# A change to a kernel

A Trainium2 kernel in raw Bass. Each change is traced through the code before it is run; then its result is given, and at the end why.

## The inputs

From the reference program:

~~~python
kernel_name = 'mk_decoder_postln_d2_seqx_r8_f0a696'
~~~

The reference program's inputs, by name, type and shape:

~~~text
x: float32 [2, 256, 256]
ctx_2048: float32 [2, 512, 256]
mask_BxS2_bk0: bool [2, 512]
L0_attn_W_qkv: float32 [768, 256]
L0_attn_W_out: float32 [256, 256]
L0_ffn_gate_w: float32 [8, 256]
L0_ffn_W: float32 [256, 256]
L0_ffn_atoms: float32 [64, 2048]
L0_ffn_expert_atom_weights: float32 [8, 64]
L0_ffn_importance: float32 [8, 2048]
L0_ffn_mask_idx: int32 [2048]
L1_attn_Wq: float32 [256, 256]
L1_attn_Wk: float32 [256, 256]
L1_attn_Wv: float32 [256, 256]
L1_attn_Wo: float32 [256, 256]
L1_xattn_Wq: float32 [256, 256]
L1_xattn_bq: float32 [256]
L1_xattn_Wkv: float32 [256, 512]
L1_xattn_bkv: float32 [512]
L1_xattn_Wp: float32 [256, 256]
L1_xattn_bp: float32 [256]
L1_ffn_w_gate: float32 [256, 64]
L1_ffn_w_shared_up: float32 [256, 128]
L1_ffn_w_shared_down: float32 [64, 256]
L1_ffn_w_up: float32 [64, 256, 64]
L1_ffn_w_down: float32 [64, 32, 256]
~~~

## The kernel

This version passes the check below. Parts that the changes do not touch are left out, as marked.

~~~python
import math
from contextlib import ExitStack
import numpy as np
import concourse.bass as bass
from concourse import mybir
from concourse.alu_op_type import AluOpType as ALU
ACT = mybir.ActivationFunctionType
AX = mybir.AxisListType
F32 = mybir.dt.float32
BF16 = mybir.dt.bfloat16
F16 = mybir.dt.float16
I32 = mybir.dt.int32
# ... lines 13 to 16 left out
P = 128
B, S, D = 2, 256, 256
N = B * S
TT = N // P
DC = D // P
# ... lines 22 to 31 left out
HX, DHX = 16, 16
PAIR = 2 * DHX
KW = 64
E1, HE, HS, TOPK, CAP = 64, 32, 64, 6, 128
EG = P // HE
NG = E1 // EG
# ... lines 38 to 43 left out
UP_PARTS = 8
# ... lines 45 to 47 left out
SHARE = ((2, 6), 9)
# ... lines 49 to 52 left out
def build(nc, t, out):
    with ExitStack() as ctx:
# ... lines 55 to 57 left out
        def sem(name):
            if name not in sems:
                sems[name] = ctx.enter_context(nc.semaphore(name))
            return sems[name]
        ps = ctx.enter_context(nc.psum_tensor("ps", [P, 8 * 512], F32))
        def bank(k, n=1):
            return ps[:, 512 * k:512 * (k + n)]
        x_tok = [sb("x_even", [P, TT, D]), sb("x_odd", [P, TT, D])]
        xT = [sb("xT_even", [P, DC, N]), sb("xT_odd", [P, DC, N])]
# ... lines 67 to 92 left out
        w_router1 = sb("w_router1", [P, DC, E1])
        w_su = sb("w_su", [P, DC, 2 * HS])
        w_sd = sb("w_sd", [HS, D])
        ident = sb("ident", [P, P])
# ... lines 97 to 112 left out
        def carve(where, at, shape, dt=F32, rows=P):
            words = math.prod(shape) * mybir.dt.size(dt) // 4
            assert at + words <= area[where].shape[1], (where, at, shape)
            v = area[where][0:rows, at:at + words]
# ... lines 117 to 141 left out
        atoms = carve("b", 0, [NS], rows=NA)
# ... lines 143 to 170 left out
        rzT1 = carve("b", 13 * N, [P], rows=H1)
# ... lines 172 to 185 left out
        pair_rows = sb("pair_rows", [HX, D])
        rzTx = sb("rzTx", [HX, P])
        attTx = sb("attTx", [P, 2, DC, P])
        kam, ksc, krs = tiny([KT, HX]), tiny([KT, HX]), tiny([KT, HX])
        vam, vsc, vrs, vup = tiny([DC]), tiny([DC]), tiny([DC]), tiny([DC])
        qam, qsc, qrs = tiny([TT, HX]), tiny([TT, HX]), tiny([TT, HX])
        mxx, nbx = tiny([TT * HX]), tiny([TT * HX])
        zx, rzx = tiny([TT, HX]), tiny([TT, HX])
        sx = carve("a", DC * E1 * 2 * HE, [3, B * M])
        pTx = [carve(where, at + k * KT * P // 2, [KT * P], I16)
               for where, at in (("a", DC * E1 * 2 * HE + 3 * B * M), ("b", 26 * N), ("b", 12 * N)) for k in range(2)]
        w_up = carve("a", 0, [DC, 2, E1 * HE])
        w_down = carve("a", DC * E1 * 2 * HE, [NG, D])
        gate1T = carve("b", 0, [N], rows=E1)
        silu = carve("b", N, [2, N])
        gated = carve("b", 18 * N, [AHEAD, N])
        gate_rows = carve("b", 24 * N, [4, N])
        gates_out = nc.dram_tensor("gates_out", (E1, N), F32).ap()
        hidden = carve("b", 5 * N, [2, N])
        shared = carve("b", 7 * N, [N], rows=HS)
        score1 = carve("b", 8 * N, [TT, E1])
        hot = carve("b", 8 * N + TT * E1, [TOPK, E1])
        picked = carve("b", 8 * N + TT * E1 + TOPK * E1, [TT, E1])
        picked_b = carve("b", 8 * N + 2 * TT * E1 + TOPK * E1, [TT, E1], BF16)
        gate1 = carve("b", 8 * N + 3 * TT * E1 + TOPK * E1, [TT, E1])
        base = 8 * N + 4 * TT * E1 + TOPK * E1
        silu_shared = carve("b", base + N, [N], rows=HS)
        top1, idx1, idx1f = tiny([TT, 8]), tiny([TT, 8], U32), tiny([TT, 8])
        sum1, rsum1 = tiny([TT]), tiny([TT])
        def proj(i):
            return bank(6 + i // 2)[:, D * (i % 2):D * (i % 2) + D]
# ... lines 217 to 223 stand in the diff
            return sum(by_scalar(k) == by_act for k in range(u))
        def turned_by_dma(eng, u):
            n = before5(u, False)
            eng.wait_ge(sem(f"turned_{n % PX}"), 16 * (n // PX + 1))
        def px_free(eng, u):
            if by_scalar(u):
                eng.wait_ge(sem("pTx_ps"), before5(u + 1, True))
            else:
                turned_by_dma(eng, u)
        def pTx_free(eng, u):
            if u >= PT:
                eng.wait_ge(sem("ox_ps"), (u - PT) // 2 + 1)
        def pTx_ready(eng, u):
            if by_scalar(u):
                eng.wait_ge(sem("pTx_act"), before5(u + 1, True))
            else:
                turned_by_dma(eng, u)
        items1 = [(i, c, hh, gp) for i in range(TT) for c in range(DC) for hh in range(1 + i % 2) for gp in range(2)]
        first1 = [next(n for n, x in enumerate(items1) if x[0] == i) for i in range(TT)] + [len(items1)]
        def blocks1(n):
            i, c, hh, gp = items1[n]
            nk = 1 + i % 2
            return [(j, b) for j in range(hh * HU // nk, (hh + 1) * HU // nk) for b in range(nk)]
        def scores1(n):
            return bank(2 * (n % 2), 2)
        block = ctx.enter_context(nc.Block())
        def linker(eng, name):
            count = [0]
            def link(ins):
                count[0] += 1
# ... lines 254 to 257 left out
        def _(sp):
# ... lines 259 to 261 left out
            load("xT", xT[0][:].rearrange("p c n -> p (c n)"), t["xT"])
# ... lines 263 to 276 left out
            load("x", x_tok[0][:], t["x"].rearrange("(i p) d -> p i d", p=P))
# ... lines 278 to 291 left out
            load("w_router1", w_router1[:], t["w_router1"].rearrange(two, p=P), of="stage6")
# ... lines 293 to 297 left out
            if STAGES >= 6:
                sp.wait_ge(sem("qTx_ps"), HX // 2)
                flat = w_up.rearrange("p c k h -> p (c k h)")
                part = DC * 2 * E1 * HE // UP_PARTS
                loaded = 0
                for u in range(TT * HX):
                    if not by_scalar(u):
# ... lines 305 to 309 left out
                    if u % 6 == 5 and loaded < UP_PARTS:
                        load("w_up", flat[:, loaded * part:(loaded + 1) * part], t["w_up"][:, loaded * part:(loaded + 1) * part])
                        loaded += 1
                sp.wait_ge(sem("px_ready"), TT * HX)
                sp.wait_ge(sem("ox_ps"), TT * HX // 2)
# ... lines 315 to 318 left out
                for g in range(NG):
                    if g >= 4:
                        sp.wait_ge(sem("hidden_ready"), g - 3)
                    rows = gates_out[EG * g:EG * (g + 1), :].unsqueeze(0).broadcast_to([HE, EG, N])
                    sp.dma_start(gate_rows[:, g % 4, :], rows).then_inc(sem(f"gate_rows_{g % 4}"), 16)
            for i in range(TT):
                sp.wait_ge(sem("x_ready"), nth(STAGES, i))
                sp.dma_start(out[i * P:(i + 1) * P, :], x_tok[STAGES % 2][:, i, :]).then_inc(sem("out_done"), 16)
            sp.wait_ge(sem("out_done"), 16 * TT)
        @block.gpsimd
        def _(pool):
# ... lines 330 to 336 left out
            link(pool.memset(ident[:], 0.0))
            pool.memset(keep_state[:, S:S + 1], 0.0)
            link(select(ident[:], [[-1, P]], 0, 1, ALU.not_equal, 1.0))
# ... lines 340 to 350 left out
            link(pool.memset(pair_rows[:], 1.0))
# ... lines 352 to 362 left out
            link(select(pair_rows[:], [[1, D]], 0, -DHX, ALU.is_ge, 0.0))
            link(select(pair_rows[:], [[-1, D]], DHX - 1, DHX, ALU.is_ge, 0.0))
# ... lines 365 to 370 left out
            def inverse_deviation(n, i):
                pool.wait_ge(sem("var_ready"), nth(n, i))
# ... lines 373 to 375 left out
            def earlier_or_self(g):
# ... lines 377 to 380 left out
                own = slice(GROUP * g, GROUP * (g + 1))
# ... lines 382 to 423 left out
            for n in range(1, STAGES + 1):
# ... lines 425 to 429 left out
                if n == 3:
                    pool.wait_ge(sem("x_ready"), nth(2, TT - 1))
# ... lines 432 to 436 left out
                if n == 5:
                    pool.wait_ge(sem("x_ready"), nth(4, TT - 1))
                    pool.memset(qTx, 0.0).then_inc(sem("qTx_cleared"), 1)
                    pool.wait_ge(sem("in_stage5"), 4 * 16)
                    pool.wait_ge(sem("xT_ps"), nth(4, TT - 1))
                    pool.tensor_tensor(out=x_tok[0][:], in0=x_tok[0][:], in1=bpx[:].unsqueeze(1).broadcast_to([P, TT, D]),
                                       op=ALU.add).then_inc(sem("bias_added"), 1)
                    for u in range(TT * HX):
                        pool.wait_ge(sem("maxx_ready"), u + 1)
# ... lines 446 to 456 left out
                if n == 3 and STAGES > 3:
                    pool.wait_ge(sem("x_ready"), nth(3, TT - 1))
# ... lines 459 to 461 left out
        def _(act):
# ... lines 463 to 472 left out
                               accum_out=later[:, j:j + 1]).then_inc(sem("same_act"), 1)
            def take_keys(k):
                act.wait_ge(sem("kx_ps"), k + 1)
                act.activation(kx[:, k, :], bank(k % 2)[:, 0:D], ACT.Copy).then_inc(sem("kx_out"), 1)
            chunk = iter(range(GROUP, SJ))
            for c in range(DC):
                for m, b in ((0, 0), (1, 2)):
                    act.wait_ge(sem("qkv_ps"), 3 * c + b + 1)
                    act.activation(exp_kq[c][:, m, :], bank(3 * c + b), ACT.Exp)
                    act.activation(relu_kq[c][:, m, :], bank(3 * c + b), ACT.Relu).then_inc(sem("exp_ready"), 1)
                    if (c, m) == (0, 0):
                        act.wait_ge(sem("mixT_ps"), 1)
                        act.activation(mixT, bank(7)[0:NA, 0:E0], ACT.Copy).then_inc(sem("mixT_ready"), 1)
                    if (c, m) != (1, 1):
                        same_entries(next(chunk))
                    if (c, m) == (1, 0):
                        act.wait_ge(sem("in_imp"), 16)
                        act.activation(imp, imp, ACT.Exp, scale=-1.0).then_inc(sem("imp_ready"), 1)
            same_entries(next(chunk))
            act.wait_ge(sem("in_keys"), 3 * 16)
            for v in range(DC * B):
                c, half = divmod(v, B)
                act.wait_ge(sem("vTx_ps"), v + 1)
                act.activation(vTx[:, c, half * M:(half + 1) * M], bank(6 + v % 2), ACT.Identity,
                               bias=bvx[:, c:c + 1]).then_inc(sem("vTx_ready"), 1)
                same_entries(next(chunk))
                if v % 2:
                    same_entries(next(chunk))
            for j in chunk:
                same_entries(j)
# ... lines 503 to 509 stand in the diff
            def stage2():
                for i in range(TT):
                    act.wait_ge(sem("nb2_ready"), i + 1)
                    act.activation(p2[:, i, :], s2[:, i, :], ACT.Exp, bias=nb2[:, i:i + 1], scale=1.0 / 16,
                                   accum_out=z2[:, i:i + 1]).then_inc(sem("p2_ready"), 1)
                    if i:
                        evac2(i - 1)
                evac2(TT - 1)
            def evac2(i):
                act.wait_ge(sem("pT2_ps"), i + 1)
                act.activation(pT2[:, i].rearrange("p k q -> p (k q)"), bank(4 + i % 2), ACT.Copy).then_inc(sem("pT2_ready"), 1)
            def take_kTx(k):
                act.wait_ge(sem("kTx_ps"), k + 1)
                act.activation(kTx[:, :, k * P:(k + 1) * P], bank(4 + k % 2).bitcast(BF16).rearrange("p (c t) -> p c t", c=HX // 2),
                               ACT.Copy).then_inc(sem("kTx_ready"), 1)
            def stage3():
                act.wait_ge(sem("gap0_ready"), 1)
                act.activation(exp0, gap0, ACT.Exp).then_inc(sem("exp0_ready"), 1)
                for k in range(EARLY, KT):
                    take_keys(k)
                for pair in range(E0 // 2):
                    for c in range(DC):
                        act.wait_ge(sem(f"deltas_{c}"), 16)
                        act.activation(delta[:, c, 2 * pair:2 * pair + 2, :],
                                       raw[:, c, :].rearrange("p (r e) -> p e r", e=E0)[:, 2 * pair:2 * pair + 2, :],
                                       ACT.Copy).then_inc(sem("delta_ready"), 1)
                for k in range(KT):
                    take_kTx(k)
            def stage4():
                for c in range(DC):
                    act.wait_ge(sem("qk1_ps"), 2 * c + 2)
                    act.wait_ge(sem("head_sel_ready"), 1)
                    for j in range(HU):
                        a = act.activation(kT1[:, c, j, :], bank(2 * c + 1), ACT.Copy, scale=head_sel[:, j:j + 1])
                    a.then_inc(sem("kT1_ready"), 1)
                for n, (i, c, hh, gp) in enumerate(items1):
                    nk = 1 + i % 2
                    act.wait_ge(sem("max1_ready"), n + 1)
                    if n >= 2:
                        act.wait_ge(sem("pT1_ps"), 2 * (n - 1))
                    heads = [(g, j) for g in (2 * gp, 2 * gp + 1) for j in range(hh * HU // nk, (hh + 1) * HU // nk)]
                    for x, (g, j) in enumerate(heads):
                        h = HU * (c * UC + g) + j
                        a = act.activation(p1[:, n % 2, x * nk * P:(x + 1) * nk * P], scores1(n)[:, x * nk * P:(x + 1) * nk * P],
                                           ACT.Exp, bias=nmx1[:, n % 2, x:x + 1], accum_out=z1[:, i, h:h + 1])
                        if x % (len(heads) // 2) == len(heads) // 2 - 1:
                            a.then_inc(sem("p1_ready"), 1)
            def stage5():
                act.wait_ge(sem("q_rounded"), 1)
                act.activation(qstack.rearrange("p i (h w) -> p (i h) w", w=KW)[:, :, 3 * DHX:KW],
                               qx.rearrange("p i (h d) -> p (i h) d", d=DHX), ACT.Copy).then_inc(sem("qstack_filled"), 1)
                act.wait_ge(sem("qTx_cleared"), 1)
                for c in range(HX // 2):
                    act.wait_ge(sem("qTx_ps"), c + 1)
                    act.activation(qTx[0:KW, c, 0, :], bank(6 + c % 2)[0:KW, 0:N // 2].bitcast(BF16), ACT.Copy).then_inc(sem("qTx_even"), 1)
                for u in range(TT * HX):
                    i, h = unit5(u)
                    act.wait_ge(sem("biasx_ready"), u + 1)
                    if u >= PX:
                        px_free(act, u - PX)
                    act.activation(px[:, u % PX, :], sx[:, u % 3, :], ACT.Exp, bias=nbx[:, u:u + 1],
                                   accum_out=zx[:, i, h:h + 1]).then_inc(sem("px_ready"), 1)
                    if u >= 2 and by_scalar(u - 2):
                        evac_px(u - 2)
                    if u % HX == 4 and i:
# ... lines 575 to 585 stand in the diff
                pTx_free(act, u)
                act.activation(pTx[u % PT], bank(4 + n % 2).bitcast(I16), ACT.Copy).then_inc(sem("pTx_act"), 1)
            def evac_sums(i):
                act.wait_ge(sem("ox_ps"), HX // 2 * (i + 1))
                if i >= 2:
                    act.wait_ge(sem("proj5"), i - 1)
                for c in range(DC):
                    a = act.activation(attTx[:, i % 2, c, :], bank(6 + i % 2)[:, c * P:(c + 1) * P], ACT.Copy,
                                       scale=vup[:, c:c + 1])
                a.then_inc(sem("sumsx_out"), 1)
            def evac_z(i):
                act.wait_ge(sem("rzTx_ps"), i + 1)
# ... lines 598 to 604 stand in the diff
                        act.wait_ge(sem("gated_ready"), g - 1)
                    act.activation(silu[:, g % 2, :], bank(g % 2), ACT.Silu).then_inc(sem("silu_ready"), 1)
                for g in range(4):
                    silu_of(g)
                act.wait_ge(sem("gate1T_ps"), 1)
                act.activation(gate1T, bank(5)[0:E1, :], ACT.Copy).then_inc(sem("gate1T_ready"), 1)
                silu_of(4)
                act.wait_ge(sem("shared_ps"), 1)
                act.activation(silu_shared, bank(4)[HS:2 * HS, :], ACT.Silu).then_inc(sem("silu_shared_ready"), 1)
                for g in range(5, NG):
                    silu_of(g)
            unit = [None, None, stage2, stage3, stage4, stage5, stage6]
            for n in range(1, STAGES + 1):
                if n > 1:
                    unit[n]()
                if n < STAGES:
                    to_xT(n)
        @block.tensor
        def _(pe):
            def dense(dst, lhsT, rhs, start=True, stop=True, **kw):
                for c in range(DC):
                    mm = pe.matmul(dst, lhsT(c), rhs(c), start=start and c == 0, stop=stop and c == DC - 1, **kw)
                return mm
            pe.wait_ge(sem("in_xT"), 16)
            for c in range(DC):
                pe.wait_ge(sem(f"in_w_qkv0_{c}"), 16)
                if c:
                    pe.wait_ge(sem("first_const_ready"), 1)
                    pe.wait_ge(sem("mix_ready"), 1)
                    pe.transpose(bank(7)[0:NA, 0:E0], mix, ident[0:E0, 0:E0]).then_inc(sem("mixT_ps"), 1)
                for k, m in enumerate((1, 2, 0)):
                    dense(bank(3 * c + k), lambda d: w_qkv0[c][:, d, m, :], lambda d: xT[0][:, d, :]).then_inc(sem("qkv_ps"), 1)
# ... lines 637 to 650 left out
                        pe.matmul(bank(3)[:, 3 * E0 * j:3 * E0 * (j + 1)], same[:, m, (j - m) * P:(j - m + 1) * P], w_parts[:, m, :],
                                  start=j == 0, stop=m == j, skip_group_check=True)
                pe.wait_ge(sem("tri_ready"), SJ // GROUP // 2 * (half + 1))
                for j in mine:
                    mm = pe.matmul(bank(3)[:, 3 * E0 * SJ + j:3 * E0 * SJ + j + 1], same_tri[:, j, :], ones_b[:, 0:1],
                                   start=False, stop=True, skip_group_check=True)
                mm.then_inc(sem("summed_ps"), 1)
            pe.wait_ge(sem("in_ctxT"), 16)
            pe.wait_ge(sem("in_keys"), 3 * 16)
            for v in range(DC * B):
                c, half = divmod(v, B)
                if v >= 2:
                    pe.wait_ge(sem("vTx_ready"), v - 1)
                dense(bank(6 + v % 2), lambda d: wkvx[:, d, D + c * P:D + (c + 1) * P],
                      lambda d: ctxT[:, d, half * M:(half + 1) * M]).then_inc(sem("vTx_ps"), 1)
                if v == 2:
                    sum_entries(0)
            pe.wait_ge(sem("exp_ready"), 1)
            pe.wait_ge(sem("phi_ready"), 1)
            def keys(k):
                if k >= 2:
                    pe.wait_ge(sem("kx_out"), k - 1)
                dense(bank(k % 2)[:, 0:D], lambda d: ctxT[:, d, k * P:(k + 1) * P], lambda d: wkvx[:, d, 0:D]).then_inc(sem("kx_ps"), 1)
            pe.wait_ge(sem("vTx_ready"), DC * B)
            pe.wait_ge(sem("in_w_out0"), 16)
            for c in range(DC):
                pe.wait_ge(sem("lin_ready"), c + 1)
                for i in range(TT):
                    mm = pe.matmul(proj(i), lin[:, c, i * P:(i + 1) * P], w_out0[:, c, :], start=c == 0 and i % 2 == 0,
                                   stop=c == DC - 1, skip_group_check=True)
                    if c == DC - 1:
# ... lines 682 to 688 stand in the diff
                        pe.wait_ge(sem("kTx_ready"), KT)
                    if i >= 2:
                        pe.wait_ge(sem("xT_ready"), nth(n, i - 2))
                    for c in range(DC):
                        mm = pe.transpose(bank(4 + i % 2)[:, c * P:(c + 1) * P], x_tok[n % 2][:, i, c * P:(c + 1) * P], ident[:])
                    mm.then_inc(sem("xT_ps"), 1)
            def tile_of(n, i):
                return lambda c: xT[n % 2][:, c, i * P:(i + 1) * P]
            def stage2():
                pe.wait_ge(sem("kx_out"), EARLY)
                transpose_x(1, [0, 1])
                sum_entries(1)
                for i in range(TT):
                    b = i // (TT // B)
                    if 1 <= i < TT - 1:
                        transpose_x(1, [i + 1])
                    pe.wait_ge(sem("xT_ready"), nth(1, i))
                    if i == 3:
                        pe.wait_ge(sem("place_ready"), 2)
                    dense(bank(i), tile_of(1, i), lambda c: ctxT[:, c, b * M:(b + 1) * M]).then_inc(sem("s2_ps"), 1)
                pe.wait_ge(sem("in_ctx"), 16)
                pe.wait_ge(sem("xT_ready"), nth(1, TT - 1))
                for i in range(TT + 1):
                    if i < TT:
                        pe.wait_ge(sem("p2_ready"), i + 1)
                        if i >= 2:
                            pe.wait_ge(sem("pT2_ready"), i - 1)
                        for k in range(MT):
                            mm = pe.transpose(bank(4 + i % 2)[:, k * P:(k + 1) * P], p2[:, i, k * P:(k + 1) * P], ident[:])
                        mm.then_inc(sem("pT2_ps"), 1)
# ... lines 719 to 725 left out
            def stage3():
# ... lines 727 to 729 left out
                for i in range(TT):
                    pe.wait_ge(sem("xT_ready"), nth(2, i))
                    mm = dense(bank(0)[:, E0 * i:E0 * (i + 1)], tile_of(2, i), lambda c: w_router0[:, c, :])
                mm.then_inc(sem("logit0_ps"), 1)
                for i in range(TT):
                    dense(proj(i), tile_of(2, i), lambda c: w_ffn0[:, c, :]).then_inc(sem("proj3"), 1)
# ... lines 736 to 746 left out
                for y in range(TT * E0 // 2):
# ... lines 748 to 751 left out
                    dense(bank(y % 4), tile_of(2, i),
# ... lines 753 to 755 left out
            def stage4():
                pe.wait_ge(sem("in_stage4"), 4 * 16)
                pe.wait_ge(sem("xT_ready"), nth(3, TT - 1))
                for c in range(DC):
                    for k, w in ((0, wq1), (1, wk1)):
                        dense(bank(2 * c + k), lambda d: w[:, d, c * P:(c + 1) * P], lambda d: xT[1][:, d, :]).then_inc(sem("qk1_ps"), 1)
                for i in range(TT):
                    dense(bank(4 + i // 2)[:, D * (i % 2):D * (i % 2) + D], tile_of(3, i), lambda d: wv1[:, d, :]).then_inc(sem("v1_ps"), 1)
# ... lines 764 to 767 left out
                def scores(n):
# ... lines 769 to 772 left out
                    heads = slice(hh * HU // nk, (hh + 1) * HU // nk)
                    for x in range(2):
                        pe.matmul(bank(2 * (n % 2) + x), ident_b[:], window[:, nk - 1, :], start=True, stop=False)
                    for b in range(nk):
                        kt = i - nk + 1 + b
                        for x in range(2):
                            rows = slice(32 * (2 * gp + x), 32 * (2 * gp + x + 1))
                            dst = bank(2 * (n % 2) + x).rearrange("p (j b k) -> p j b k", b=nk, k=P)[:, :, b, :]
                            mm = pe.matmul(dst, qT1[rows, c, i * P:(i + 1) * P], kT1[rows, c, heads, kt * P:(kt + 1) * P],
                                           start=False, stop=b == nk - 1)
                    mm.then_inc(sem("s1_ps"), 1)
                def turn(n):
                    for x in range(2):
# ... lines 786 to 788 left out
                        for y in range(4):
                            mm = pe.transpose(bank(4 + x)[:, y * P:(y + 1) * P], p1[:, n % 2, (4 * x + y) * P:(4 * x + y + 1) * P], ident[:])
# ... lines 791 to 808 left out
                def turn_z(i):
                    pe.wait_ge(sem("rz1_ready"), i + 1)
                    if i:
                        pe.wait_ge(sem("res4_ready"), i)
                    pe.transpose(bank(7)[0:H1, 0:P], rz1[:, i, :], ident[:]).then_inc(sem("rzT1_ps"), 1)
                def spread_z(i):
                    pe.wait_ge(sem("rzT1_ready"), i + 1)
                    for c in range(DC):
                        mm = pe.matmul(bank(7)[:, (1 + c) * P:(2 + c) * P], head_rows[:, c * P:(c + 1) * P], rzT1,
                                       start=True, stop=True)
                    mm.then_inc(sem("zf1_ps"), 1)
                def project(i):
                    pe.wait_ge(sem("att1_ready"), i + 1)
                    dense(bank(7)[:, 0:D], lambda c: attT1[:, i % 2, c, :], lambda c: wo1[:, c, :]).then_inc(sem("proj4"), 1)
# ... lines 823 to 827 left out
                for n in range(len(items1) + 1):
# ... lines 829 to 832 left out
                    for i in range(TT - 1):
                        if n == first1[i + 1] + 1:
                            turn_z(i)
                        if n == first1[i + 1] + 2:
                            spread_z(i)
# ... lines 838 to 841 left out
                turn_z(TT - 1)
                spread_z(TT - 1)
                project(TT - 1)
            def stage5():
                pe.wait_ge(sem("in_stage5"), 4 * 16)
                pe.wait_ge(sem("xT_ready"), nth(4, TT - 1))
                for i in range(TT):
                    dense(bank(i // 2)[:, D * (i % 2):D * (i % 2) + D], tile_of(4, i), lambda d: wqx[:, d, :]).then_inc(sem("qx_ps"), 1)
# ... lines 850 to 863 left out
                units = TT * HX
                def scores(u):
                    i, h = unit5(u)
                    if u >= 2:
                        pe.wait_ge(sem("maxx_ready"), u - 1)
# ... lines 869 to 881 left out
                def apply(m):
# ... lines 883 to 889 left out
                    for k in range(KT):
                        for dst, h, p in two:
                            mm = pe.matmul(dst, ivh[:, k * HX + h, :], p[:, k * P:(k + 1) * P],
                                           start=first and k == 0, stop=not first and k == KT - 1)
                    mm.then_inc(sem("ox_ps"), 1)
                def turn_z(i):
                    pe.wait_ge(sem("rzx_ready"), i + 1)
                    pe.wait_ge(sem("sumsx_out"), i + 1)
                    pe.transpose(bank(6 + i % 2)[0:HX, 0:P], rzx[:, i, :], ident[:]).then_inc(sem("rzTx_ps"), 1)
                def spread_z(i):
                    pe.wait_ge(sem("rzTx_ready"), i + 1)
                    for c in range(DC):
                        mm = pe.matmul(bank(6 + i % 2)[:, D + c * P:D + (c + 1) * P], pair_rows[:, c * P:(c + 1) * P], rzTx[:],
                                       start=True, stop=True)
                    mm.then_inc(sem("zfx_ps"), 1)
                def project(i):
                    pe.wait_ge(sem("attx_ready"), i + 1)
                    dense(bank(6 + i % 2)[:, 0:D], lambda c: attTx[:, i % 2, c, :], lambda c: wpx[:, c, :]).then_inc(sem("proj5"), 1)
                pe.wait_ge(sem("in_stage5"), 4 * 16)
                for u in range(3):
                    scores(u)
                for u in range(units + 3):
                    if u + 3 < units:
                        scores(u + 3)
                    if 1 <= u <= units and by_scalar(u - 1):
                        turn(u - 1)
                    if u > HX and u % HX == 5:
                        turn_z(u // HX - 1)
                    if u > HX and u % HX == 7:
                        spread_z(u // HX - 1)
                    if u > HX and u % HX == 10:
# ... lines 921 to 945 stand in the diff
                for i in range(TT):
                    for k in range(i + 1):
                        mm = pe.matmul(bank(6)[:, E1 * i:E1 * (i + 1)], (tri_b if k == i else ones_b)[:], picked_b[:, k, :],
                                       start=k == 0, stop=k == i)
                mm.then_inc(sem("count_ps"), 1)
                up(4)
                pe.wait_ge(sem("gate1_ready"), 1)
                for i in range(TT):
                    mm = pe.transpose(bank(5)[0:E1, i * P:(i + 1) * P], gate1[:, i, :], ident[:])
                mm.then_inc(sem("gate1T_ps"), 1)
                dense(bank(4), lambda c: w_su[:, c, :], lambda c: xT[1][:, c, :]).then_inc(sem("shared_ps"), 1)
                up(5)
                def down(g):
                    pe.wait_ge(sem("hidden_ready"), g + 1)
                    for i in range(TT):
                        mm = pe.matmul(proj(i), hidden[:, g % 2, i * P:(i + 1) * P], w_down[:, g, :],
                                       start=g == 0 and i % 2 == 0, stop=g == NG - 1, skip_group_check=True)
                        if g == NG - 1:
                            mm.then_inc(sem("proj6"), 1)
                    if g < NG - 1:
                        mm.then_inc(sem("hidden_used"), 1)
                pe.wait_ge(sem("score1_ready"), 1)
                pe.wait_ge(sem("in_w_down"), 16)
                for g in range(NG):
                    down(g)
                    if g == 0:
                        pe.wait_ge(sem("shared_ready"), 1)
                        for i in range(TT):
                            pe.matmul(proj(i), shared[:, i * P:(i + 1) * P], w_sd[:], start=False, stop=False, skip_group_check=True)
                    if g + AHEAD < NG:
# ... lines 976 to 983 left out
        def _(dve):
            link = linker(dve, "dve_chain")
            TS, TTN, STT = dve.tensor_scalar, dve.tensor_tensor, dve.scalar_tensor_tensor
# ... lines 987 to 1006 left out
            def places():
# ... lines 1008 to 1010 left out
                link(STT(out=offset, in0=idx_low, scalar=float(D), in1=idx_high, op0=ALU.mult, op1=ALU.add))
                link(TTN(out=offset, in0=offset, in1=at_trash, op=ALU.subtract))
            def place_entries(half):
                mine = slice(SJ // 2 * half, SJ // 2 * (half + 1))
# ... lines 1015 to 1033 left out
            for c in range(DC):
# ... lines 1035 to 1037 left out
                link(STT(out=phi_k, in0=exp_kq[c][:, 0, :], scalar=1.0, in1=relu_kq[c][:, 0, :], op0=ALU.min, op1=ALU.add))
# ... lines 1039 to 1047 left out
                STT(out=phi_q, in0=exp_kq[c][:, 1, :], scalar=1.0, in1=relu_kq[c][:, 1, :], op0=ALU.min,
# ... lines 1049 to 1061 left out
            def norm_scale(n, i):
                dve.wait_ge(sem("rstd_ready"), nth(n, i))
                TS(x_tok[n % 2][:, i, :], res[:, i, :], meanvar[:, i, 0:1], rstd[:, i:i + 1],
                   ALU.subtract, ALU.mult).then_inc(sem("x_ready"), 1)
# ... lines 1066 to 1074 left out
            def residual1(i):
                projected(1, i)
                dve.wait_ge(sem("in_x"), 16)
                link(STT(out=res[:, i, :], in0=proj(i), scalar=16 ** -0.5, in1=x_tok[0][:, i, :], op0=ALU.mult, op1=ALU.add))
# ... lines 1079 to 1103 left out
            def quantise_values(c):
# ... lines 1105 to 1107 left out
                link(TS(vup[:, c:c + 1], vsc[:, c:c + 1], 1.0 / TINY16, None, ALU.mult))
# ... lines 1109 to 1111 left out
            def residual2(i):
# ... lines 1113 to 1115 left out
                link(STT(out=res[:, i, :], in0=proj(i), scalar=rz2[:, i:i + 1], in1=x_tok[1][:, i, :], op0=ALU.mult, op1=ALU.add))
            def residual(n):
                def add(i):
                    projected(n, i)
                    link(TTN(out=res[:, i, :], in0=proj(i), in1=x_tok[(n - 1) % 2][:, i, :], op=ALU.add))
                return add
            def residual3(i):
# ... lines 1123 to 1125 left out
                link(TTN(out=res[:, i, :], in0=proj(i), in1=x_tok[0][:, i, :], op=ALU.add))
                for y in range(E0 // 2 * i, E0 // 2 * (i + 1)):
                    dve.wait_ge(sem("y_ps"), y + 1)
                    e = 2 * (y % (E0 // 2))
                    link(STT(out=res[:, i, :], in0=bank(y % 4)[:, 0:D], scalar=gate0[:, i, e:e + 1], in1=res[:, i, :],
                             op0=ALU.mult, op1=ALU.add))
                    STT(out=res[:, i, :], in0=bank(y % 4)[:, D:2 * D], scalar=gate0[:, i, e + 1:e + 2], in1=res[:, i, :],
# ... lines 1133 to 1160 left out
            def stage4():
# ... lines 1162 to 1198 left out
                def normalise(i):
                    dve.wait_ge(sem("zf1_ps"), i + 1)
                    dve.wait_ge(sem("sums1_out"), i + 1)
                    a = attT1[:, i % 2].rearrange("p c q -> p (c q)")
                    TTN(out=a, in0=bank(7)[:, P:P + D], in1=a, op=ALU.mult).then_inc(sem("att1_ready"), 1)
                def add(i):
                    dve.wait_ge(sem("proj4"), i + 1)
                    TTN(out=res[:, i, :], in0=bank(7)[:, 0:D], in1=x_tok[1][:, i, :], op=ALU.add).then_inc(sem("res4_ready"), 1)
# ... lines 1207 to 1218 left out
                for n in range(len(items1)):
                    for i in range(TT - 1):
# ... lines 1221 to 1224 left out
                        if n == first1[i + 1] + 3:
                            normalise(i)
# ... lines 1227 to 1240 left out
                normalise(TT - 1)
# ... lines 1242 to 1244 left out
            def stage5():
# ... lines 1246 to 1270 left out
                def maximum(u):
                    dve.wait_ge(sem("sx_ps"), u + 1)
                    i, h = unit5(u)
                    if u >= 3:
                        dve.wait_ge(sem("px_ready"), u - 2)
                    dve.tensor_tensor_reduce(sx[:, u % 3, :], bank(2 * (u % 2), 2), zero[:].broadcast_to([P, B * M]),
                                             qsc[:, i, h:h + 1], LOWEST, ALU.add, ALU.max,
                                             mxx[:, u:u + 1]).then_inc(sem("maxx_ready"), 1)
                def invert_z(i):
                    dve.wait_ge(sem("px_ready"), HX * (i + 1))
                    dve.reciprocal(rzx[:, i, :], zx[:, i, :]).then_inc(sem("rzx_ready"), 1)
                def normalise(i):
                    dve.wait_ge(sem("zfx_ps"), i + 1)
                    a = attTx[:, i % 2].rearrange("p c q -> p (c q)")
                    TTN(out=a, in0=bank(6 + i % 2)[:, D:2 * D], in1=a, op=ALU.mult).then_inc(sem("attx_ready"), 1)
                def add(i):
                    dve.wait_ge(sem("proj5"), i + 1)
                    dve.wait_ge(sem("bias_added"), 1)
                    TTN(out=res[:, i, :], in0=bank(6 + i % 2)[:, 0:D], in1=x_tok[0][:, i, :], op=ALU.add).then_inc(sem("res5_ready"), 1)
                    dve.wait_ge(sem("res5_ready"), i + 1)
                units = TT * HX
                maximum(0)
                maximum(1)
                for u in range(units):
                    if u + 2 < units:
                        maximum(u + 2)
                    if u >= HX:
                        i = u // HX - 1
                        if u % HX == 1:
                            invert_z(i)
                        if u % HX == 9:
                            normalise(i)
                        if u % HX == 11:
                            add(i)
# ... lines 1305 to 1312 stand in the diff
            def stage6():
                dve.wait_ge(sem("score1_ready"), 1)
                ids = iota_row[:, 0:E1].unsqueeze(1).broadcast_to([P, TOPK, E1])
                for i in range(TT):
                    last = dve.max(top1[:, i, :], score1[:, i, :])
                link(last)
                for i in range(TT):
                    last = dve.max_index(idx1[:, i, :], top1[:, i, :], score1[:, i, :])
                link(last)
                link(dve.tensor_copy(idx1f, idx1))
                link(dve.tensor_reduce(sum1, top1[:, :, 0:TOPK], AX.X, ALU.add))
                link(dve.reciprocal(rsum1, sum1))
                def gate(g):
                    dve.wait_ge(sem("silu_ready"), g + 1)
                    TTN(out=gated[:, g % AHEAD, :], in0=bank(2 + g % 2), in1=silu[:, g % 2, :], op=ALU.mult).then_inc(sem("gated_ready"), 1)
                for i in range(TT):
                    link(TTN(out=hot, in0=idx1f[:, i, 0:TOPK].unsqueeze(2).broadcast_to([P, TOPK, E1]), in1=ids, op=ALU.is_equal))
                    link(dve.tensor_reduce(picked[:, i, :], hot.rearrange("p k e -> p e k"), AX.X, ALU.add))
                    dve.tensor_copy(picked_b[:, i, :], picked[:, i, :]).then_inc(sem("picked_ready"), 1)
                    if i % 2 == 0:
                        gate(i // 2)
                link(TTN(out=gate1, in0=picked, in1=score1, op=ALU.mult))
                link(TTN(out=gate1, in0=gate1, in1=rsum1.unsqueeze(2).broadcast_to([P, TT, E1]), op=ALU.mult))
                gate(2)
                gate(3)
                dve.wait_ge(sem("count_ps"), 1)
                flat = gate1.rearrange("p i e -> p (i e)")
                STT(out=flat, in0=bank(6)[:, 0:TT * E1], scalar=float(CAP), in1=flat, op0=ALU.is_le, op1=ALU.mult).then_inc(sem("gate1_ready"), 1)
                gate(4)
                dve.wait_ge(sem("silu_shared_ready"), 1)
                TTN(out=shared, in0=bank(4)[0:HS, :], in1=silu_shared, op=ALU.mult).then_inc(sem("shared_ready"), 1)
# ... lines 1344 to 1363 left out
def _layout(a):
    def rows(v, shape):
# ... lines 1366 to 1370 left out
    return {
        "x": x, "xT": x.T.reshape(DC, P, N).transpose(1, 0, 2).reshape(P, -1), "w_qkv0_0": w_qkv0[0], "w_qkv0_1": w_qkv0[1],
        "w_out0": a["L0_attn_W_out"].T,
        "ctx": ctx, "ctxT": ctx.T, "mask": rows(a["mask_BxS2_bk0"], (B, M)),
        "w_router0": a["L0_ffn_gate_w"].T, "w_ffn0": a["L0_ffn_W"].T, "atoms": a["L0_ffn_atoms"],
        "mix": a["L0_ffn_expert_atom_weights"], "imp": a["L0_ffn_importance"].reshape(E0, SJ, P).transpose(2, 1, 0).reshape(P, -1),
        "idx": idx.reshape(SJ, P).T, "idx_row": rows(idx, (NS,)),
        "wq1": a["L1_attn_Wq"].T, "wk1": a["L1_attn_Wk"].T, "wv1": a["L1_attn_Wv"].T, "wo1": a["L1_attn_Wo"].T,
        "wqx": a["L1_xattn_Wq"], "wkvx": a["L1_xattn_Wkv"], "wpx": a["L1_xattn_Wp"],
        "bqx": rows(a["L1_xattn_bq"], (D,)), "bkx": rows(a["L1_xattn_bkv"][0:D], (D,)),
        "bvx": a["L1_xattn_bkv"][D:2 * D].reshape(DC, P).T, "bpx": rows(a["L1_xattn_bp"], (D,)),
        "w_router1": a["L1_ffn_w_gate"], "w_su": a["L1_ffn_w_shared_up"], "w_sd": a["L1_ffn_w_shared_down"],
        "w_up": a["L1_ffn_w_up"].reshape(NG, EG, DC, P, 2, HE).transpose(3, 2, 4, 0, 5, 1).reshape(P, -1),
        "w_down": a["L1_ffn_w_down"].reshape(NG, EG, HE, D).transpose(0, 2, 1, 3).reshape(E1 * HE, D),
# ... lines 1385 to 1400 left out
~~~

## The check

Each version is built for the chip and then run in the instruction-level simulator with its race detector on. The run must end, and the outputs must be finite and agree with the reference within bounds. A version can fail by a data race, a semaphore race, a deadlock, NaN or inf, wrong values, a read of memory that it has not written, or a refusal by the build. The simulator fills memory that was never written with NaN and refuses most reads of bytes that still belong to an earlier tile. The race detector takes semaphore waits and drains, with what follows from them, as order. Queue order serves between TensorE's matmuls and transposes, except in the row-tile case below; on another engine it does not order a compute instruction's write after an earlier compute instruction's read, whatever the distance. It also counts as data races, when nothing orders them, two engines on one PSUM bank and 32-partition quadrant, reads included; two matmuls from different row tiles of one tiling mode into one bank and quadrant; and two Pool instructions in which different Q7 cores both read or both write the same 16 partitions, the cores being counted from each operand's start partition. A wait on an engine's compute instruction covers its earlier compute instructions. Most reads of SBUF or PSUM bytes last written under another tensor's name are refused, padding included.

## Change 1, to the kernel above

~~~diff
--- before.py
+++ after.py
@@ -217,7 +217,7 @@
         def nth(n, i):
             return TT * (n - 1) + i + 1
         def by_scalar(u):
-            return u % SHARE[1] in SHARE[0]
+            return u % SHARE[1] in SHARE[0] or u >= TT * HX - 2
         def unit5(u):
             return u // HX, HEADS[u % HX]
         def before5(u, by_act):
@@ -503,7 +503,7 @@
             for k in range(EARLY):
                 take_keys(k)
             def to_xT(n):
-                for i in range(TT):
+                for i in range(TT - 1 if n == 5 else 0, TT):
                     act.wait_ge(sem("xT_ps"), nth(n, i))
                     slot = bank(4 + i % 2)[:, 0:D].rearrange("p (c t) -> p c t", c=DC)
                     act.activation(xT[n % 2][:, :, i * P:(i + 1) * P], slot, ACT.Copy).then_inc(sem("xT_ready"), 1)
@@ -575,11 +575,13 @@
                         evac_sums(i - 1)
                     if u % HX == 6 and i:
                         evac_z(i - 1)
-                for u in (TT * HX - 2, TT * HX - 1):
-                    if by_scalar(u):
-                        evac_px(u)
-                evac_sums(TT - 1)
-                evac_z(TT - 1)
+                evac_px(TT * HX - 2)
+                act.wait_ge(sem("rzTx_ps"), TT)
+                act.activation(rzTx[:], bank(6)[0:HX, 0:P], ACT.Copy).then_inc(sem("rzTx_ready"), 1)
+                evac_px(TT * HX - 1)
+                act.wait_ge(sem("zfx_ps"), TT)
+                act.wait_ge(sem("proj5"), TT - 1)
+                act.activation(attTx[:, 0].rearrange("p c q -> p (c q)"), bank(6)[:, D:2 * D], ACT.Copy).then_inc(sem("sumsx_out"), 1)
             def evac_px(u):
                 n = before5(u + 1, True)
                 act.wait_ge(sem("pTx_ps"), n)
@@ -598,7 +600,7 @@
                 act.activation(rzTx[:], bank(6 + i % 2)[0:HX, 0:P], ACT.Copy).then_inc(sem("rzTx_ready"), 1)
             def stage6():
                 act.wait_ge(sem("score1_ps"), 1)
-                act.activation(score1.rearrange("p i e -> p (i e)"), bank(7)[:, 0:TT * E1], ACT.Sigmoid).then_inc(sem("score1_ready"), 1)
+                act.activation(score1.rearrange("p i e -> p (i e)"), bank(6)[:, 0:TT * E1], ACT.Sigmoid).then_inc(sem("score1_ready"), 1)
                 def silu_of(g):
                     act.wait_ge(sem("up_ps"), g + 1)
                     if g >= 2:
@@ -682,7 +684,8 @@
                         mm.then_inc(sem("proj1"), 1)
             for k in range(EARLY):
                 keys(k)
-            def transpose_x(n, tiles=range(TT)):
+            def transpose_x(n, tiles=None):
+                tiles = tiles or range(TT - 1 if n == 5 else 0, TT)
                 for i in tiles:
                     pe.wait_ge(sem("x_ready"), nth(n, i))
                     if n == 3 and i == 0:
@@ -921,25 +924,48 @@
                         project(u // HX - 1)
                     if u % HX == 4 and u > 2 * HX and u < units:
                         pe.wait_ge(sem("res5_ready"), u // HX - 1)
+                    if u == units:
+                        pe.wait_ge(sem("res5_ready"), TT - 1)
+                        pe.wait_ge(sem("rzx_ready"), TT)
+                        pe.transpose(bank(6)[0:HX, 0:P], rzx[:, TT - 1, :], ident[:]).then_inc(sem("rzTx_ps"), 1)
+                    if u == units + 2:
+                        pe.wait_ge(sem("rzTx_ready"), TT)
+                        for c in range(DC):
+                            mm = pe.matmul(bank(6)[:, D + c * P:D + (c + 1) * P], pair_rows[:, c * P:(c + 1) * P], rzTx[:],
+                                           start=True, stop=True)
+                        mm.then_inc(sem("zfx_ps"), 1)
+                        for i in range(TT - 1):
+                            route(i)
                     if u >= 4 and u % 2 == 0:
                         apply(u // 2 - 2)
-                turn_z(TT - 1)
-                spread_z(TT - 1)
+                    if u == units - 2:
+                        pe.wait_ge(sem("maxx_ready"), units - 1)
+                        for i in range(TT - 1):
+                            pe.wait_ge(sem("x_ready"), nth(5, i))
+                            for c in range(DC):
+                                mm = pe.transpose(bank(i // 2)[:, D * (i % 2) + c * P:D * (i % 2) + (c + 1) * P],
+                                                  x_tok[1][:, i, c * P:(c + 1) * P], ident[:])
+                            mm.then_inc(sem("xT_ps"), 1)
                 project(TT - 1)
+                pe.wait_ge(sem("maxx_ready"), units)
+                pe.wait_ge(sem("in_w_up"), 16 * UP_PARTS)
+                up_part(0, slice(0, (TT - 1) * P))
+            def route(i):
+                if i == 0:
+                    pe.wait_ge(sem("in_stage6"), 3 * 16)
+                pe.wait_ge(sem("xT_ready"), nth(5, i))
+                return dense(bank(6)[:, E1 * i:E1 * (i + 1)], tile_of(5, i), lambda c: w_router1[:, c, :])
+            def up_part(g, tokens):
+                xs = lambda c: xT[1][:, c, tokens]
+                rows = slice(P * g, P * (g + 1))
+                dense(bank(g % 2)[:, tokens], lambda c: w_up[:, c, 0, rows], xs)
+                return dense(bank(2 + g % 2)[:, tokens], lambda c: w_up[:, c, 1, rows], xs)
             def stage6():
-                pe.wait_ge(sem("in_stage6"), 3 * 16)
-                for i in range(TT):
-                    pe.wait_ge(sem("xT_ready"), nth(5, i))
-                    mm = dense(bank(7)[:, E1 * i:E1 * (i + 1)], tile_of(5, i), lambda c: w_router1[:, c, :])
-                mm.then_inc(sem("score1_ps"), 1)
+                route(TT - 1).then_inc(sem("score1_ps"), 1)
                 def up(g):
                     if g >= 2:
                         pe.wait_ge(sem("gated_ready"), g - 1)
-                    xs = lambda c: xT[1][:, c, :]
-                    rows = slice(P * g, P * (g + 1))
-                    dense(bank(g % 2), lambda c: w_up[:, c, 0, rows], xs)
-                    dense(bank(2 + g % 2), lambda c: w_up[:, c, 1, rows], xs).then_inc(sem("up_ps"), 1)
-                pe.wait_ge(sem("in_w_up"), 16 * UP_PARTS)
+                    up_part(g, slice((TT - 1) * P if g == 0 else 0, N)).then_inc(sem("up_ps"), 1)
                 for g in range(4):
                     up(g)
                 pe.wait_ge(sem("picked_ready"), TT)
@@ -1305,8 +1331,17 @@
                             norm_stats(5, i)
                         if u % HX == NORM_AT:
                             norm_scale(5, i)
+                for i in range(TT - 1):
+                    dve.wait_ge(sem("xT_ps"), nth(5, i))
+                    slot = bank(i // 2)[:, D * (i % 2):D * (i % 2) + D].rearrange("p (c t) -> p c t", c=DC)
+                    dve.tensor_copy(xT[1][:, :, i * P:(i + 1) * P], slot).then_inc(sem("xT_ready"), 1)
                 invert_z(TT - 1)
-                normalise(TT - 1)
+                dve.wait_ge(sem("sumsx_out"), TT)
+                dve.wait_ge(sem("ox_ps"), TT * HX // 2)
+                for c in range(DC):
+                    a = STT(out=attTx[:, 1, c, :], in0=bank(7)[:, c * P:(c + 1) * P], scalar=vup[:, c:c + 1], in1=attTx[:, 0, c, :],
+                            op0=ALU.mult, op1=ALU.mult)
+                a.then_inc(sem("attx_ready"), 1)
                 add(TT - 1)
                 norm_stats(5, TT - 1)
                 norm_scale(5, TT - 1)
~~~

### Trace

**Step 1. The hunks in diff order.**
- `by_scalar` gains units 62 and 63 (TT*HX = 64).
- `to_xT(5)` on ScalarE shrinks to tile 3 (xT[1], `xT_ready`).
- The ScalarE tail of stage 5 becomes `evac_px(62)`, rzTx from bank 6, `evac_px(63)`, then a copy of bank 6 columns 256..511 into attTx[:, 0] with `sumsx_out`.
- `score1` is read from bank 6, not 7.
- `transpose_x(5)` shrinks to tile 3.
- TensorE stage 5: at u = 62, transposes of tiles 0..2 into banks 0 and 1 (`xT_ps`). At u = 64, rzx to bank 6. At u = 66, spread into bank 6 (`zfx_ps`), then `route(0..2)` into bank 6. After `project(3)`, `up_part(0, 0:384)` into banks 0 and 2.
- TensorE stage 6 is left with `route(3)` and the rest of `up(0)`.
- VectorE: copies tiles 0..2 from banks 0 and 1 into xT[1] (`xT_ready`), then forms attTx[:, 1] from bank 7, vup and attTx[:, 0].

**Step 2. Counts for the scalar share.** Below 62, u % 9 in (2, 6) gives 2, 6, 11, 15, 20, 24, 29, 33, 38, 42, 47, 51, 56, 60, which is 14 units. Units 62 and 63 are numbers 15 and 16.
- The ScalarE loop evacuates up to u - 2 = 61, and the tail does 62 and 63, so none is missed or doubled.
- TensorE runs `turn(62)` at u = 63 and `turn(63)` at u = 64 under `1 <= u <= units`.
- The body of `turn` is left out. `evac_px` reads bank 4 + n % 2, so bank 5 and then bank 4.
- `pTx_free` waits for `ox_ps` at 29 for both (PT = 6). `apply(28)` supplies that at u = 60. The counts agree.

**Step 3. Can the new tail deadlock?**
- VectorE's copies wait for `xT_ps` 17..19, which TensorE posts at u = 62 after `maxx_ready` 63. `maximum(62)` ran at VectorE's u = 60.
- `invert_z(3)` follows and posts `rzx_ready` 4, which TensorE awaits at u = 64. It needs `px_ready` 64 from ScalarE's loop, whose inputs come from scores issued by u = 60.
- ScalarE waits for `rzTx_ps` 4 (TensorE u = 64), and TensorE waits for `rzTx_ready` 4 at u = 66.
- `apply(31)` needs `pTx_act` 16, from `evac_px(63)`. `sumsx_out` 4 needs `zfx_ps` 4 and `proj5` 3, both earlier on TensorE.
- `attx_ready` 4 then releases `project(3)`.

No cycle shows.

**Step 4. `xT_ready` with two producers.** Could a wait be met by the wrong increment? ScalarE posts 13..16 for n = 4, and TensorE waits for 16 at the start of stage 5. VectorE's 17..19 come after `xT_ps` 17, which TensorE posts later. ScalarE's 20 follows `xT_ps` 20, issued by `transpose_x(5)` after `route(2)` waited for 19. The chain is ordered, so no semaphore race.

**Step 5. Overwritten SBUF.**
- xT[1] was last read by TensorE in stage 4, and VectorE's wait on `xT_ps` covers that.
- attTx[:, 0] was last read by `project(2)`; ScalarE waits with `act.wait_ge(sem("proj5"), TT - 1)`, value 3.
- attTx[:, 1] was read by `project(1)`, covered through `sumsx_out` 4, which follows that wait.
- The new `STT` has bank 7 as its only PSUM tensor. The other tensor and the [P, 1] scalar are in SBUF, which is legal.

**Step 6. Banks 0 and 1 at u = 62.** Are they free? `maximum(62)` reads banks 0 and 1, and `pe.wait_ge(sem("maxx_ready"), units - 1)` waits for 63, so the first transposes are ordered after it.

The transposes then go: i = 0 to bank 0 columns 0..255, `xT_ps` 17; i = 1 to bank 0 columns 256..511, `xT_ps` 18; i = 2 to bank 1, `xT_ps` 19.

VectorE's first trip is `dve.wait_ge(sem("xT_ps"), nth(5, i))` with value 17, then `tensor_copy` out of bank 0 columns 0..255. At 17 only tile 0 is known to have landed. Does anything hold VectorE until tile 1's transposes are done?
- `maximum(63)` waits for `sx_ps` 64, from scores issued at u = 60, and for `px_ready` 61. Neither implies TensorE's u = 62 block is complete.
- Conversely, TensorE waits only for `x_ready` 18 before i = 1, posted inside VectorE's earlier loop. It does not wait for the copy.

So TensorE may write bank 0 on all four quadrants while VectorE reads bank 0. Disjoint columns do not help: the Trainium skill's PSUM page says collisions go by bank and 32-partition quadrant, and raise an error even at disjoint columns. This pair is unordered.

**Step 7. Bank 6 at u = 64 to 66.** `res5_ready` 3 shows that `add(2)` has read bank 6, so the rzx transpose is safe. ScalarE's rzTx read precedes `rzTx_ready` 4, so the spread is safe. After `mm.then_inc(sem("zfx_ps"), 1)` TensorE goes straight on to `route(0..2)`, writing bank 6 columns 0..191.

`route` waits for `in_stage6` and `xT_ready` 17..19. VectorE posted those before `rzx_ready` 4, which TensorE already took at u = 64.

ScalarE, released by `zfx_ps` 4, reads `bank(6)[:, D:2 * D]`. What would order `route(0)` after that read? `sumsx_out` 4 is awaited only by VectorE, and its effect reaches TensorE at `project(3)`, after the routes. `apply(31)` also stands after the routes. Nothing orders them: TensorE write against ScalarE read on the same bank and quadrants, a second conflict.

**Step 8. Remaining places.**
- `up_part(0)` writes bank 0 after `route(2)` took `xT_ready` 19, so VectorE's reads there are over; bank 2 waits for `maxx_ready` 64.
- Later `up(0)` fills columns 384..511 with its own start; the first 384 columns are complete and are not accumulated again.
- Bank 7: VectorE's `STT` waits for `ox_ps` 32, and `project(3)` waits for `attx_ready` 4, so those are ordered.
- Arithmetic: sums times vup times spread reciprocal is the former product in another order, so values should hold.

**Step 9. Weighing.** The arithmetic, counts and waits for progress hold together. Two PSUM bank conflicts remain: bank 0 (VectorE copy of tile 0 against TensorE transpose of tile 1) and bank 6 (ScalarE copy of the spread against `route`). Neither has a closing wait in the printed lines. Bank 0 comes first in program order; bank 6 is the more likely to overlap in time, since both sides are released by the same event. The forecast is a data race reported by the detector.

Verdict before the run: it fails with a data race (chance of passing: 4 in 100).

### Result

The version failed with a data race.

~~~text
PsumBankConflict: PSUM bank conflict (core 0): DVE READ(ps) and the earlier PE WRITE(ps) both use PSUM bank 0, partitions 0-31, and nothing orders them: the earlier instruction is PE instruction #1644 and engine DVE is only synchronized with PE instructions through #1642.
Prior Instruction I-3524 :  PE Matmult out=[dt.float32@ps_set+384:[[4096, 128], [1, 128]]] in=[dt.float32@ident_set:[[128, 128], [1, 128]], dt.float32@x_odd_set+384:[[1024, 128], [1, 128]]] start_tensor_calc=True stop_tensor_calc=True is_transpose=True tile_size=(128, 128) tile_position=(0, 0)  update:S[xT_ps]++1
Current Instruction I-4836 : DVE TensorCopy wait:S[xT_ps]>=17 out=[dt.float32@xT_odd_set:[[1024, 128], [512, 2], [1, 128]]] in=[dt.float32@ps_set:[[4096, 128], [1, 256]]]  update:S[xT_ready]++1
~~~

## Trying a fix

Step 6 found it: PE #1644, output ps+384, is tile 1's second transpose; DVE's tile 0 copy, waiting `xT_ps` 17, is ordered only through #1642. The copies need 19. Step 7's bank 6 conflict remains behind it: `route(0)` needs `sumsx_out` 4.

~~~diff
--- before.py
+++ after.py
@@ -935,4 +935,5 @@
                                            start=True, stop=True)
                         mm.then_inc(sem("zfx_ps"), 1)
+                        pe.wait_ge(sem("sumsx_out"), TT)
                         for i in range(TT - 1):
                             route(i)
@@ -1333,5 +1334,5 @@
                             norm_scale(5, i)
                 for i in range(TT - 1):
-                    dve.wait_ge(sem("xT_ps"), nth(5, i))
+                    dve.wait_ge(sem("xT_ps"), nth(5, TT - 2))
                     slot = bank(i // 2)[:, D * (i % 2):D * (i % 2) + D].rearrange("p (c t) -> p c t", c=DC)
                     dve.tensor_copy(xT[1][:, :, i * P:(i + 1) * P], slot).then_inc(sem("xT_ready"), 1)
~~~

At 19 all transposes into banks 0 and 1 are complete. At `sumsx_out` 4 ScalarE has read bank 6, so the routes may write it. Neither wait should deadlock: `x_ready` 19 is posted inside VectorE's loop, and ScalarE's tail needs `turn(63)`, `zfx_ps` 4 and `proj5` 3, all earlier on TensorE than the new wait. The counts do not change. The remaining risk is a further fault in left-out lines such as `turn` or `apply`. Chance of passing: 88 in 100.

The patched version passed the check.

The pass confirms that the two waits together leave no fault for the check; it was not run on a chip. The patch cures the conflict but over-orders: "The copies need 19" is false for tiles 0 and 1, for which 18 suffices. Their copies lose their overlap with tile 2's transposes. No run tested the `sumsx_out` wait alone. It also holds `apply(31)`, which writes bank 7 and could stand before it.

## Why change 1 failed

The deciding rule, given by the check and the Trainium skill's PSUM page, is that accesses by two engines to one bank and 32-partition quadrant conflict when nothing orders them, even at disjoint columns. Before the change, `bank(4 + i % 2)` put consecutive tiles in different banks, and TensorE's wait for `xT_ready` of tile i - 2 kept it off a bank still being read. On a chip an overlap would be harmful: the PSUM page measures `PSUM_COLLISION` and wrong data for colliding readers. Whether the two overlap there is not run.

The trace in hindsight. The trace's forecast was right, and step 6 decided it. The second conflict, in step 7, follows from the printed lines by the same rule, but no run reported it: the first run stopped at bank 0, and the patched version already had the wait for `sumsx_out` 4. The patched version's pass supports the doubts closed in steps 3, 4 and 8. Step 2 leaned on the left-out body of `turn`.

To carry over. When a change packs several TensorE outputs into one PSUM bank and another engine drains them piece by piece, check that each read is ordered, before or after, against every write to that bank and quadrant, not just against the write of its own columns. The read can wait for the later writes, or those writes can wait for the read.
